# A change to a kernel

A Trainium2 kernel in raw Bass. Each change is traced through the code before it is run; then its result is given, and at the end why.

## The inputs

From the reference program:

~~~python
kernel_name = 'mk_decoder_preln_d1_seqx_r4_86ef7a'
~~~

The reference program's inputs, by name, type and shape:

~~~text
x: float32 [16, 128, 1024]
ctx_4096: float32 [16, 128, 1024]
L0_attn_weight_qkv: float32 [6144, 1024]
L0_attn_weight_proj: float32 [1024, 4096]
L0_xattn_Wq: float32 [1024, 1024]
L0_xattn_bq: float32 [1024]
L0_xattn_Wk: float32 [1024, 1024]
L0_xattn_bk: float32 [1024]
L0_xattn_Wv: float32 [1024, 1024]
L0_xattn_bv: float32 [1024]
L0_xattn_interference: float32 [16, 4, 4]
L0_xattn_amp: float32 [1]
L0_xattn_Wo: float32 [1024, 1024]
L0_xattn_bo: float32 [1024]
L0_ffn_U_top: float32 [1024, 64]
L0_ffn_S_top: float32 [64]
L0_ffn_Vh_top: float32 [64, 1024]
L0_ffn_U_tail: float32 [1024, 960]
L0_ffn_S_tail: float32 [960]
L0_ffn_Vh_tail: float32 [960, 1024]
L0_ffn_U_tail_r: float32 [1024, 4]
L0_ffn_S_tail_r: float32 [4]
L0_ffn_Vh_tail_r: float32 [4, 1024]
L0_ffn_alpha: float32 [64]
L0_ffn_beta: float32 [64]
L0_ffn_D: float32 [4]
L0_ffn_R: float32 [4, 4]
L0_ffn_bias: float32 [1024]
~~~

## The kernel

This version passes the check below. Parts that the changes do not touch are left out, as marked.

~~~python
import numpy as np
import concourse.bass as bass
from concourse import mybir
from contextlib import ExitStack
F32 = mybir.dt.float32
F32R = mybir.dt.float32r
ALU = mybir.AluOpType
ACT = mybir.ActivationFunctionType
AX = mybir.AxisListType
P = 128
D = 1024
KC = D // P
HALF = 512
TOKENS = 2048
TILES = 4
BT = TILES * P
BLOCKS = TOKENS // BT
EPS = 1e-5
MASKED = -1e30
SEQ = 16
KVH = 8
QPG = 4
HD = 128
# ... lines 24 to 29 stand in the diff
MS = 4
# ... lines 31 to 38 stand in the diff
        nc.tensor.matmul(out, ah, bl, start=False, stop=False)
        ins = nc.tensor.matmul(out, al, bh, start=False, stop=(last and i == len(parts) - 1))
    return ins
def tile_of(array, index):
    return array[bass.ds(index, 1)].rearrange("a p n -> (a p) n")
class Constants:
    IDENT_READY = 4
    MASKS_READY = 8
    def __init__(self, nc, ctx, sems, ident, causal_t, coef, bias_qkv, eps, b_nat, inter_rows, inter_all, amp_col, s_sb, s_all, alpha, beta):
        def sb(name, shape):
            return ctx.enter_context(nc.sbuf_tensor(f"set_{name}", shape, F32))
        def sem(name):
            return sems.enter_context(nc.semaphore(f"set_{name}"))
        self.nc, self.ident, self.causal_t, self.coef = nc, ident, causal_t, coef
        self.bias_qkv, self.eps = bias_qkv, eps
        self.b_nat, self.inter_rows, self.inter_all, self.amp_col = b_nat, inter_rows, inter_all, amp_col
        self.s_sb, self.s_all, self.alpha, self.beta = s_sb, s_all, alpha, beta
        self.ab = sb("ab", [R_TOP, 2])
        self.mix = sb("mix", [P, CH, P])
        self.same_i = sb("same_i", [P, CH, MS, 2, MS])
        self.inter = sb("inter", [P, CH, MS])
        self.amp = sb("amp", [P, 1])
        self.amp01 = sb("amp01", [P, 1])
        self.same_hd = sb("same_hd", [P, 2 * DK])
        self.same_m = sb("same_m", [P, MS])
        self.mix_rows = sb("mix_rows", [P, CH, MS])
        self.bias_raw = sb("bias_raw", [P, CH, 3])
        self.causal = sb("causal", [P, P])
        self.small_loaded = sem("small_loaded")
        self.masks_built = sem("masks_built")
        self.steps = sem("steps")
        self.bias_mixed = sem("bias_mixed")
    def load(self, sp):
        sp.dma_start(self.inter[:], self.inter_rows).then_inc(self.small_loaded, 16)
        sp.dma_start(self.amp[:], self.amp_col).then_inc(self.small_loaded, 16)
        sp.dma_start(self.bias_raw[:], self.b_nat).then_inc(self.small_loaded, 16)
        sp.dma_start(self.coef[:], self.inter_all).then_inc(self.small_loaded, 16)
        sp.dma_start(self.s_sb[:], self.s_all).then_inc(self.small_loaded, 16)
        sp.dma_start(self.ab[:, 0:1], self.alpha).then_inc(self.small_loaded, 16)
        sp.dma_start(self.ab[:, 1:2], self.beta).then_inc(self.small_loaded, 16)
    def masks(self, pool):
        masks_built, ident, causal, same_hd = self.masks_built, self.ident, self.causal, self.same_hd
# ... lines 81 to 136 left out
    def bias(self, pe, bias_ps):
        pe.wait_ge(self.steps, self.MIX_READY)
        pe.wait_ge(self.small_loaded, 112)
        for c in range(CH):
            ins = self.nc.tensor.matmul(bias_ps[:, c * 3:c * 3 + 3], self.mix[:, c], self.bias_raw[:, c],
                                        start=True, stop=True)
        ins.then_inc(self.bias_mixed, 1)
    def take_bias(self, dve, bias_ps, s_masked):
        dve.wait_ge(self.bias_mixed, 1)
        self.nc.vector.tensor_copy(self.bias_qkv[:].rearrange("p c w -> p (c w)"), bias_ps[:, 0:CH * 3]
# ... lines 147 to 166 stand in the diff
        self.moments_done = sem("moments_done")
        self.std_done = sem("std_done")
        self.rstd_done = sem("rstd_done")
        self.normal = sem("normal")
        self.turned = sem("turned")
        self.hi_done = sem("hi_done")
        self.lo_done = sem("lo_done")
    def moments(self, dve, b, tiles=range(TILES)):
        nc = self.nc
        for t in tiles:
            dve.wait_ge(self.loaded[t], b * 16 + 16)
# ... lines 178 to 186 left out
    def prepare(self, act, function, i):
        self.nc.scalar.activation(self.table[:, i:i + 1], self.eps[:], function)
# ... lines 189 to 201 left out
        t, half = r // 2, r % 2
# ... lines 203 to 208 left out
        t, half = r // 2, r % 2
        return a[:, 4 * half:4 * half + 4, t * P:(t + 1) * P]
    def high(self, act, b, r, bank):
        act.wait_ge(self.turned, b * self.GROUPS + (r + 1))
        self.nc.scalar.activation(self.part(self.xh, r), bank[:].rearrange("p (k n) -> p k n", k=4), ACT.Copy
                                  ).then_inc(self.hi_done, 1)
# ... lines 215 to 219 left out
    def __init__(self, b, g, par, proj=True, attn=True, nxt=True, next_g=None, cross=False, norm=False,
                 steady=True):
        self.b, self.g, self.par = b, g, par
        self.n = b * 8 + g
        self.m = self.n + (-1)
        self.proj, self.attn = proj, attn
        self.nxt = nxt
        self.next_g = g + 1 if next_g is None else next_g
        self.cross = cross
        self.norm = norm
        self.steady = steady
        self.splits = attn and not steady
        self.attn_g = 7 if cross else g + (-1)
        self.attn_b = b + (-1) if cross else b
def unrolled(first_block, step):
    first_block()
    step(Step(0, 0, 0, attn=False, steady=False))
    for b in range(BLOCKS):
        last = b == BLOCKS - 1
        for g in range(1, 7):
            step(Step(b, g, g % 2, steady=not last))
        if not last:
            step(Step(b, 7, 1, next_g=0, norm=True))
            step(Step(b + 1, 0, 0, cross=True))
# ... lines 244 to 250 stand in the diff
        def sb(name, shape, dt=F32):
            return ctx.enter_context(nc.sbuf_tensor(name, shape, dt))
        def bank(name):
# ... lines 254 to 260 stand in the diff
        ph, pl = (a[:].rearrange("p (h r) n -> p h (r n)", h=QPG) for a in halves)
        last_ph, last_pl = (a[:].rearrange("p (h r) n -> p h (r n)", h=QPG) for a in (ln.xh, ln.xl))
        kT = sb("sa_kT", [P, 2, BT])
        qT = sb("sa_qT", [P, 2, QPG, BT])
        vT = sb("sa_vT", [P, BT])
# ... lines 266 to 273 left out
        oh = sb("sa_oh", [P, TILES, QPG * P], F32R)
        ol = sb("sa_ol", [P, TILES, QPG * P], F32R)
        raw = sb("sa_raw", [P, D])
        term = sb("sa_term", [P, HALF])
        foldh = sb("sa_foldh", [P, D], F32R)
        foldl = sb("sa_foldl", [P, D], F32R)
        mixed = f32(foldl[:])
        consts = Constants(nc, ctx, sems, ident, causal_t, coef, bias_qkv, eps, **small_inputs)
        u_ps = [bank(f"sa_u{i}") for i in range(2)]
        pr_ps = [bank(f"sa_pr{i}") for i in range(2)]
        s_ps, v_ps = bank("sa_s"), bank("sa_vt")
        o_ps = [bank(f"sa_o{i}") for i in range(2)]
        turn_ps = [s_ps, o_ps[0], o_ps[1], v_ps]
        wraw_loaded = [sem(f"sa_wraw_loaded{i}") for i in range(3)]
        praw_loaded = [sem(f"sa_praw_loaded{i}") for i in range(QPG)]
        acc_loaded = [sem(f"sa_acc_loaded{t}") for t in range(TILES)]
        x1_stored = [sem(f"sa_x1_stored{t}") for t in range(TILES)]
# ... lines 291 to 293 left out
        p_split = sem("sa_p_split")
# ... lines 295 to 301 left out
        exp_done = sem("sa_exp_done")
# ... lines 303 to 308 left out
        pr_done = sem("sa_pr_done")
        pr_free = sem("sa_pr_free")
        raw_loaded = sem("sa_raw_loaded")
# ... lines 312 to 317 stand in the diff
        fold_stored = sem("sa_fold_stored")
        HEAD_MIXES = 2 * MS - 1
        MIXES = 2 * HEAD_MIXES
        FOLDS = 3 * CH
        last_oh, last_ol = (a[:, 1:3].rearrange("p a (t x) -> p (a t) x", t=TILES // 2) for a in (wh, wl))
        def quad_part(a, q):
# ... lines 324 to 331 stand in the diff
        @block.sync
        def _(sp):
            def weights(g, n, u):
                sp.wait_ge(w_split, n * U + (u + 1))
                sp.dma_start(wraw[:, u % 3], tile_of(wqkv, g * U + u)).then_inc(wraw_loaded[u % 3], 16)
            def load_x(b):
                for t in range(TILES):
                    sp.dma_start(ln.x[:, t], tile_of(x_rows, b * TILES + t)).then_inc(ln.loaded[t], 16)
            def load_acc(b):
                for t in range(TILES):
                    sp.dma_start(acc[:, t], tile_of(x_rows, b * TILES + t)).then_inc(acc_loaded[t], 16)
# ... lines 343 to 349 left out
            def first_weights(u):
                sp.wait_ge(fold_stored, 32 * (FOLDS + 1))
                first = CH * [1, 0, 2][u]
                sp.dma_start(f32(wh[:, u]), tile_of(w_folded_hi, first)).then_inc(next_w_loaded[u], 16)
                sp.dma_start(f32(wl[:, u]), tile_of(w_folded_lo, first)).then_inc(next_w_loaded[u], 16)
            def load_factor(s, i):
                if s.splits:
                    sp.wait_ge(fold_split, tile_number(s, i))
                    sp.dma_start(raw[:], tile_of(factors[i], s.attn_g)).then_inc(raw_loaded, 16)
            def store_factor(s, i):
                if s.splits:
                    sp.wait_ge(fold_split, tile_number(s, i + 1))
                    sp.dma_start(tile_of(factors_hi[i], s.attn_g), f32(foldh[:])).then_inc(fold_stored, 16)
                    sp.dma_start(tile_of(factors_lo[i], s.attn_g), f32(foldl[:])).then_inc(fold_stored, 16)
            def step(s):
# ... lines 365 to 375 stand in the diff
                if s.proj:
                    for h in range(QPG):
                        sp.wait_ge(p_split, s.n * QPG + (h + 1))
                        sp.dma_start(praw[:, h], tile_of(wproj, s.g * QPG + h)).then_inc(praw_loaded[h], 16)
# ... lines 380 to 392 left out
                if s.steady:
                    sp.wait_ge(fold_split, s.m + 1)
                    sp.dma_start(tile_of(w_folded_hi, s.m), f32(foldh[:])).then_inc(fold_stored, 16)
                    sp.dma_start(tile_of(w_folded_lo, s.m), f32(foldl[:])).then_inc(fold_stored, 16)
                if s.proj and not s.attn:
                    load_acc(0)
                if s.cross or not s.proj:
                    for t in range(TILES):
                        if t == TILES - 1 and not s.proj:
                            store_factor(s, 1)
                        sp.wait_ge(pr_free, s.m * PR + (2 * t + 4))
                        sp.dma_start(tile_of(x1, s.attn_b * TILES + t), acc[:, t]).then_inc(x1_stored[t], 16)
                if s.cross:
                    for t in range(TILES):
# ... lines 407 to 415 stand in the diff
        @block.gpsimd
        def _(pool):
            pool.sem_inc(w_split, 3)
            pool.sem_inc(p_split, QPG)
            pool.sem_inc(mix_steps, MIXES)
            consts.masks(pool)
            def weights(n, u):
                pool.wait_ge(w_hi, n * U + (u + 1))
                nc.gpsimd.tensor_tensor(wl[:, u % 3], wraw[:, u % 3], f32(wh[:, u % 3]), ALU.subtract
                                        ).then_inc(w_split, 1)
# ... lines 426 to 605 left out
        def _(act):
            act.sem_inc(u_copied, 2)
            act.sem_inc(fold_stored, 32)
            def weights(n, u):
# ... lines 610 to 620 stand in the diff
                dst = [kT[:, s.par], vT[:]] + [qT[:, s.par, h] for h in range(QPG)]
                def copy_unit(u):
                    if not s.proj:
                        return
                    act.wait_ge(u_done, n * U + (u + 1))
                    nc.scalar.activation(dst[u], u_ps[u % 2][:], ACT.Copy).then_inc(u_copied, 1)
# ... lines 627 to 798 left out
class CrossStep:
    def __init__(self, n):
        self.n, self.m = n, n - 1
        self.b, self.g = n // CH, n % CH
        self.proj = n < BLOCKS * CH
        self.attn = n > 0
        self.attn_b, self.attn_g = self.m // CH, self.m % CH
        self.next = n + 1 < BLOCKS * CH
        self.next_g = (self.g + 1) % CH
        self.more = self.proj and self.b < BLOCKS - 1
        self.first = self.g == 0 and self.proj
# ... lines 810 to 817 stand in the diff
    PAIRS = SLOTS // 2
    PC = P // PAIRS
# ... lines 820 to 825 stand in the diff
    DP = 32
    SH = SLOTS // 2
    VW = 2 * (DK + DP)
    with ExitStack() as ctx:
        def sb(name, shape, dt=F32):
            return ctx.enter_context(nc.sbuf_tensor(name, shape, dt))
        def psum(name, cols=HALF):
# ... lines 833 to 839 stand in the diff
        craw = sb("ca_craw", [P, BT])
# ... lines 841 to 843 left out
        kh = sb("ca_kh", [P, BT], F32R)
        kl = sb("ca_kl", [P, BT], F32R)
        qh = sb("ca_qh", [P, BT], F32R)
        ql = sb("ca_ql", [P, BT], F32R)
        kstack = sb("ca_kstack", [PARTS * PC, PAIRS, 2, BT], F32R)
        qstack = sb("ca_qstack", [PARTS * PC, PAIRS, BT], F32R)
        vT = sb("ca_vT", [P, BT])
        v = sb("ca_v", [P, TILES * PAIRS, VW])
# ... lines 852 to 855 left out
        total = sb("ca_total", [P, 2, SLOTS])
        inv = sb("ca_inv", [P, 2, SLOTS])
        oh = sb("ca_oh", [P, 2, P], F32R)
        ol = sb("ca_ol", [P, 2, P], F32R)
        u_ps = [psum(f"ca_u{i}") for i in range(2)]
        s_ps = psum("ca_s", 2 * HALF)
        t_ps = psum("ca_t", 2 * HALF)
        o_ps = psum("ca_o_ps")
        x_ps = psum("ca_x")
        acc_loaded = [sem(f"ca_acc_loaded{t}") for t in range(TILES)]
# ... lines 866 to 872 left out
        u_hi = sem("ca_u_hi")
        u_free = sem("ca_u_free")
        v_turned = sem("ca_v_turned")
        v_placed = sem("ca_v_placed")
        k_hi_stored = sem("ca_k_hi_stored")
        k_lo_stored = sem("ca_k_lo_stored")
        q_hi_stored = sem("ca_q_hi_stored")
        q_lo_stored = sem("ca_q_lo_stored")
        cleared = sem("ca_cleared")
        k_stacked = sem("ca_k_stacked")
        q_stacked = sem("ca_q_stacked")
# ... lines 884 to 886 left out
        exp_done = sem("ca_exp_done")
# ... lines 888 to 895 left out
        pr_done = sem("ca_pr_done")
        x_free = sem("ca_x_free")
# ... lines 898 to 903 stand in the diff
            return o_ps if (t, half) == (TILES - 1, 1) else x_ps
        def turn_bank(i, b):
            if b and i < EARLY:
                return o_ps[:]
# ... lines 908 to 913 stand in the diff
                first = CH * WHICH[u]
                sp.dma_start(f32(wh[:, u]), tile_of(w_folded_hi, g + first)).then_inc(w_loaded[u], 16)
                sp.dma_start(f32(wl[:, u]), tile_of(w_folded_lo, g + first)).then_inc(w_loaded[u], 16)
            def next_weights(s, u):
                if s.next:
                    sp.wait_ge(u_done, s.n * U + 1 + unit_order(s.n, u))
                    weights(u, s.next_g)
            def load(b, dst, sem_of_tile, ts):
                for t in ts:
                    sp.dma_start(dst[:, t], tile_of(x1_by_i, b * TILES + t)).then_inc(sem_of_tile[t], 16)
# ... lines 924 to 926 left out
            def stack_keys(a, part):
                by_slot = part.rearrange("(r w d) n -> w d r n", w=2, d=DK)
                for w in range(2):
                    rows = slice(a * PC + w * DK, a * PC + (w + 1) * DK)
                    sp.dma_start(f32(kstack[rows, :, w]), by_slot[w]).then_inc(k_stacked, 16)
            def stack_queries(a, part):
                sp.dma_start(f32(qstack[a * PC:(a + 1) * PC]), part.rearrange("(r p) n -> p r n", p=PC)
                             ).then_inc(q_stacked, 16)
            def store_x2(s, t):
                sp.wait_ge(x_free, s.m * PR + (2 * t + 3))
                sp.dma_start(tile_of(x2, s.attn_b * TILES + t), acc[:, t]).then_inc(x2_stored[t], 16)
            def load_out(s):
                sp.wait_ge(ow_split, s.n + 1)
                sp.dma_start(owraw[:], tile_of(wo, s.g)).then_inc(owraw_loaded, 16)
# ... lines 941 to 947 stand in the diff
                    next_weights(STEPS[s.m], 2)
                if after_closing:
                    store_x2(STEPS[s.m], TILES - 1)
                if s.more:
                    load_context(s.b + 1, s.g)
                if s.proj:
                    if s.attn:
                        load_out(s)
                    if after_closing:
                        load_acc(s.b, 1)
# ... lines 958 to 1003 stand in the diff
                        store_x2(s, 1)
                        load_acc(s.b, 0)
# ... lines 1006 to 1041 left out
        def _(pe):
            pe.sem_inc(pr_done, 1)
            def turn_x(b, i, m):
                r = TURNS[i]
                t, half = r // 2, r % 2
                bank = turn_bank(i, b)
# ... lines 1048 to 1055 left out
                else:
                    pe.wait_ge(x_free, m * PR + (i - EARLY))
                for k in range(4):
                    ins = nc.tensor.transpose(bank[:, k * P:(k + 1) * P],
                                              ln.x[:, t, (4 * half + k) * P:(4 * half + k + 1) * P], ident[:])
# ... lines 1061 to 1067 stand in the diff
                            pe.wait_ge(w_loaded[u], n * 32 + 32)
                            pe.wait_ge(u_free, n * U + 1 + unit_order(n, u))
                        if u == 0 and s.first:
                            pe.wait_ge(c_split, s.b * KC + (k + 1))
                        if u == 1 and s.first and k % 4 == 0:
# ... lines 1073 to 1077 left out
                        ins = three_passes(nc, u_ps[(n * U + unit_order(n, u)) % 2][:],
                                           [(wh[:, u, k * P:(k + 1) * P], wl[:, u, k * P:(k + 1) * P], bh, bl)],
                                           first=k == 0, last=k == KC - 1)
# ... lines 1081 to 1088 left out
                def turn_v():
                    if not s.attn:
                        return
                    pe.wait_ge(u_free, n * U + 2)
                    pe.wait_ge(probsT_ready, m * TILES + 1)
                    for t in range(TILES):
                        ins = nc.tensor.transpose(t_ps[:, t * P:(t + 1) * P], vT[:, t * P:(t + 1) * P], ident[:])
                    ins.then_inc(v_turned, 1)
                def scores(t):
                    if not s.attn:
# ... lines 1099 to 1105 stand in the diff
                                               kstack[:, r, :, t * P:(t + 1) * P], start=True, stop=True)
                    ins.then_inc(s_done, 1)
                def turn_probs(t):
# ... lines 1109 to 1114 left out
                    for j in range(SLOTS):
                        ins = nc.tensor.transpose(t_ps[:, j * P:(j + 1) * P], probs[:, t % 2, j], ident[:])
                    ins.then_inc(probs_turned, 1)
# ... lines 1118 to 1202 left out
        def _(act):
            act.sem_inc(probsT_ready, 1)
            act.sem_inc(exp_done, 2)
# ... lines 1206 to 1209 left out
            def high_x(b, i):
                act.wait_ge(ln.turned, b * ln.GROUPS + (i + 1))
                nc.scalar.activation(ln.part(ln.xh, TURNS[i]), turn_bank(i, b).rearrange("p (k n) -> p k n", k=4),
                                     ACT.Copy).then_inc(ln.hi_done, 1)
            def step(s):
                n, m = s.n, s.m
# ... lines 1216 to 1224 stand in the diff
                                         bias=bias_qkv[:, s.g, w:w + 1]).then_inc(u_hi, 1)
                def out_weights():
                    if not s.attn:
                        return
                    act.wait_ge(pr_done, m * PR + 1)
# ... lines 1230 to 1260 left out
                if not s.attn:
                    ln.prepare(act, ACT.Sqrt, 0)
                    ln.deviations(act, 0)
                    ln.prepare(act, ACT.Exp, 1)
# ... lines 1265 to 1270 stand in the diff
                high_now(2)
                exps(0, 0)
# ... lines 1273 to 1300 left out
        def _(dve):
# ... lines 1302 to 1309 left out
            def step(s):
# ... lines 1311 to 1449 left out
                add_projected(3, 0)
                next_normal(1)
# ... lines 1452 to 1458 stand in the diff
        def sb(name, shape, dt=F32):
# ... lines 1460 to 1471 stand in the diff
        v_rows = sb("ff_vrows", [STACK, D])
        v_stack = sb("ff_vstack", [STACK, D], F32R)
        d_stack = sb("ff_dstack", [STACK, D], F32R)
        bias_sb = sb("ff_bias", [P, D])
        weh = sb("ff_weh", [P, KC, D], F32R)
        wel = sb("ff_wel", [P, KC, D], F32R)
        banks = [ctx.enter_context(nc.psum_tensor(f"ff_ps{i}", [P, HALF], F32)) for i in range(8)]
# ... lines 1479 to 1491 stand in the diff
        s_steps = sem("ff_s_steps")
        delta_mm = sem("ff_delta_mm")
# ... lines 1494 to 1512 left out
        def _(sp):
# ... lines 1514 to 1516 left out
            sp.wait_ge(cleared, 2)
# ... lines 1518 to 1527 stand in the diff
                sp.wait_ge(x2_stored[t], 16 * BLOCKS)
            for t in range(TILES):
                sp.dma_start(ln.x[:, t], x2[t]).then_inc(ln.loaded[t], 16)
            for k in range(KC):
                sp.wait_ge(v_used, k + 1)
                sp.dma_start(f32(vh_sb[:, k]), v_hi[k, :, HALF:D]).then_inc(v_loaded[k // 2], 16)
                sp.dma_start(f32(vl_sb[:, k]), v_lo[k, :, HALF:D]).then_inc(v_loaded[k // 2], 16)
            def load_acc(b, t):
                sp.wait_ge(stored[t], b * 16 + STORED)
                sp.dma_start(acc[:, t], tile_of(x2, b * TILES + t)).then_inc(acc_loaded[t], 16)
# ... lines 1538 to 1540 left out
            with sp.Fori(0, BLOCKS - 1) as b:
# ... lines 1542 to 1548 left out
                load_acc(b, 3)
            for t in range(TILES):
                load_acc(BLOCKS - 1, t)
# ... lines 1552 to 1565 stand in the diff
                    ic, half = (first + w) // 2, w % 2
# ... lines 1567 to 1586 stand in the diff
            for k in range(KC):
                pe.wait_ge(v_loaded[k // 2], 64)
                factors(8, k, range(8))
# ... lines 1590 to 1595 left out
            def project(b, t):
                pe.wait_ge(ln.lo_done, b * ln.GROUPS + (2 * t + 2))
                for half in range(2):
                    use = 2 * t + half
                    pe.wait_ge(y_free, b * YB + (use + 1))
                    cols = slice(half * HALF, (half + 1) * HALF)
# ... lines 1602 to 1624 left out
            def high(b, *rs):
                for r in rs:
                    ln.high(act, b, r, turn_ps[r % 4])
# ... lines 1628 to 1715 left out
def decoder_layer(nc, a, out):
    x1 = nc.dram_tensor("x1", (TOKENS // P, P, D), F32, kind="Internal").ap()
    x2 = nc.dram_tensor("x2", (TOKENS // P, P, D), F32, kind="Internal").ap()
    w_folded_hi = nc.dram_tensor("w_folded_hi", (3 * CH, P, D), F32, kind="Internal").ap()
    w_folded_lo = nc.dram_tensor("w_folded_lo", (3 * CH, P, D), F32, kind="Internal").ap()
    k_parts = nc.dram_tensor("k_parts", (2, P, BT), F32, kind="Internal").ap()
    q_parts = nc.dram_tensor("q_parts", (2, P, BT), F32, kind="Internal").ap()
    u_hi, u_lo, v_hi, v_lo = [nc.dram_tensor(name, (KC, P, D), F32, kind="Internal").ap()
                              for name in ("u_hi", "u_lo", "v_hi", "v_lo")]
    with ExitStack() as sems, ExitStack() as ctx:
        def sb(name, shape, stack=ctx, dt=F32):
            return stack.enter_context(nc.sbuf_tensor(name, shape, dt))
        ident = sb("ident", [P, P])
# ... lines 1729 to 1734 stand in the diff
            causal_t = sb("causal_t", [P, QW], first_phases)
            s_sb = sb("s_sb", [P, KC], first_phases)
            coef = sb("coef", [P, CH, MS, 2, MS], first_phases)
            small_inputs = {"b_nat": a["b_nat"], "inter_rows": a["inter_rows"], "inter_all": a["inter_all"],
                            "amp_col": a["amp_col"], "s_sb": s_sb, "s_all": a["s_all"], "alpha": a["alpha"],
# ... lines 1740 to 1752 stand in the diff
    g = {}
    g["x_rows"] = c(np.transpose(i["x"], (1, 0, 2))).reshape(TOKENS // P, P, D)
    w = i["L0_attn_weight_qkv"].reshape(KVH, QPG + 2, HD, KC, P)[:, [QPG, QPG + 1] + list(range(QPG))]
    g["wqkv"] = c(np.transpose(w, (0, 1, 4, 3, 2))).reshape(KVH * (QPG + 2), P, D)
    g["wproj"] = c(i["L0_attn_weight_proj"].T).reshape(KVH * QPG, P, D)
# ... lines 1758 to 1765 left out
    ctx = np.transpose(i["ctx_4096"].reshape(BLOCKS, BT, KC, P), (0, 2, 3, 1))
# ... lines 1767 to 1793 left out
~~~

## The check

Each version is built for the chip and then run in the instruction-level simulator with its race detector on. The run must end, and the outputs must be finite and agree with the reference within bounds. A version can fail by a data race, a semaphore race, a deadlock, NaN or inf, wrong values, a read of memory that it has not written, or a refusal by the build. The simulator fills memory that was never written with NaN and refuses most reads of bytes that still belong to an earlier tile. The race detector takes semaphore waits and drains, with what follows from them, as order. Queue order serves between TensorE's matmuls and transposes, except in the row-tile case below; on another engine it does not order a compute instruction's write after an earlier compute instruction's read, whatever the distance. It also counts as data races, when nothing orders them, two engines on one PSUM bank and 32-partition quadrant, reads included; two matmuls from different row tiles of one tiling mode into one bank and quadrant; and two Pool instructions in which different Q7 cores both read or both write the same 16 partitions, the cores being counted from each operand's start partition. A wait on an engine's compute instruction covers its earlier compute instructions. Most reads of SBUF or PSUM bytes last written under another tensor's name are refused, padding included.

## Change 1, to the kernel above

~~~diff
--- before.py
+++ after.py
@@ -24,6 +24,7 @@
 SELF_SCALE = 1.0 / HD ** 0.5
 QW = 32
 QUADS = P // QW
+EARLY_ROWS = P - P // BLOCKS
 CH = D // P
 SLOTS = 8
 DK = 16
@@ -31,8 +32,23 @@
 CROSS_SCALE = 1.0 / DK ** 0.5
 R_TOP = 64
 R_INT = 4
+AHEAD = 3
+IN_TAIL = 7
+U_GROUP = [0, 1, 2, 3, 3, 4, 4, 5]
+TAIL = {1: (0, 0), 2: (0, 1), 3: (1, 0), 4: (1, 1), 7: (2, 0), 9: (2, 1), 10: (3, 0), 12: (3, 1), 13: (4, 0), 15: (4, 1),
+        17: (5, 0), 18: (5, 1), 19: (6, 0), 20: (6, 1), 21: (0, 2), 22: (0, 3), 23: (1, 2)}
 def f32(ap):
     return ap.bitcast(F32)
+def factor_part(shared, k):
+    three, token_halves = shared
+    if k < AHEAD:
+        return [a[:, k] for a in three]
+    return [a[:].rearrange("p (h r) n -> p h (r n)", r=2)[:, k - AHEAD] for a in token_halves]
+def factor_pass(nc, out, v_halves, u_halves, k, w, first, last=False):
+    rows = slice((w // 2) * P, (w // 2 + 1) * P)
+    cols = slice((w % 2) * HALF, (w % 2 + 1) * HALF)
+    return three_passes(nc, out, [(v_halves[0][:, k, rows], v_halves[1][:, k, rows],
+                                   u_halves[0][:, cols], u_halves[1][:, cols])], first=first, last=last)
 def three_passes(nc, out, parts, first=True, last=True):
     for i, (ah, al, bh, bl) in enumerate(parts):
         nc.tensor.matmul(out, ah, bh, start=(first and i == 0), stop=False)
@@ -147,20 +163,20 @@
                                    ).then_inc(s_masked, 1)
 class NormBuffers:
     GROUPS = 2 * TILES
-    def __init__(self, nc, ctx, sems, tag, eps, offset=None, halves=None):
+    def __init__(self, nc, ctx, sems, tag, eps, x, halves, offset=None):
         self.nc, self.eps, self.offset = nc, eps, offset
         def sb(name, shape, dt=F32):
             return ctx.enter_context(nc.sbuf_tensor(f"{tag}_{name}", shape, dt))
         def sem(name):
             return sems.enter_context(nc.semaphore(f"{tag}_{name}"))
-        self.x = sb("x", [P, TILES, D])
+        self.x = x
         self.stats = sb("stats", [P, TILES, 12])
         self.mv = sb("mv", [P, TILES, 2])
         self.std = sb("std", [P, TILES])
         self.idle = sb("idle", [P, 1])
         self.table = sb("table", [P, 2])
         self.rstd = sb("rstd", [P, TILES])
-        self.xh, self.xl = halves or (sb("xh", [P, KC, BT], F32R), sb("xl", [P, KC, BT], F32R))
+        self.xh, self.xl = halves
         self.loaded = [sem(f"x_loaded{t}") for t in range(TILES)]
         self.offset_added = sem("offset_added") if offset is not None else None
         self.stats_done = sem("stats_done")
@@ -244,7 +260,8 @@
     step(Step(BLOCKS - 1, 7, 1, nxt=False, steady=False))
     step(Step(BLOCKS - 1, 8, 0, proj=False, nxt=False, steady=False))
 def self_attention_phase(nc, sems, ident, causal_t, coef, bias_qkv, eps, small_inputs, x_rows, wqkv, wproj, w_turned, w_folded_hi, w_folded_lo, x1,
-                         s_sb, factors, factors_hi, factors_lo, halves, wh, wl, ctxT, next_w_loaded):
+                         s_sb, factors, factors_hi, factors_lo, tokens, token_halves, halves, wh, wl, ctxT,
+                         next_w_loaded):
     U = 2 + QPG
     PR = TILES * 2
     with ExitStack() as ctx:
@@ -254,7 +271,7 @@
             return ctx.enter_context(nc.psum_tensor(name, [P, HALF], F32))
         def sem(name):
             return sems.enter_context(nc.semaphore(name))
-        ln = NormBuffers(nc, ctx, sems, "sa_ln", eps)
+        ln = NormBuffers(nc, ctx, sems, "sa_ln", eps, tokens, token_halves)
         acc = sb("sa_acc", [P, TILES, D])
         wraw = sb("sa_wraw", [P, 3, D])
         praw = sb("sa_praw", [P, QPG, D])
@@ -312,6 +329,7 @@
         mix_steps = sem("sa_mix_steps")
         raw_scaled = sem("sa_raw_scaled")
         context_loaded = sem("sa_context_loaded")
+        tokens_early = sem("sa_tokens_early")
         context_hi = sem("sa_context_hi")
         fold_hi = sem("sa_fold_hi")
         fold_split = sem("sa_fold_split")
@@ -324,8 +342,9 @@
             return a.rearrange("p t (h q n) -> p (t h) q n", q=QUADS, n=QW)[:, :, q]
         def quad_bank(q):
             return turn_ps[q][:].rearrange("p (k n) -> p k n", n=QW)
+        x1_by_i = x1.rearrange("t p n -> (t p) n").rearrange("(j i) n -> i j n", i=SEQ)
         def raw_context(k):
-            return ln.x[:, k // 2, (k % 2) * HALF:(k % 2 + 1) * HALF]
+            return praw[:, k // 2, (k % 2) * HALF:(k % 2 + 1) * HALF]
         def tile_number(s, i):
             return s.m * 2 + (i - FOLDS)
         block = ctx.enter_context(nc.Block())
@@ -365,11 +384,16 @@
                 load_factor(s, 0)
                 if s.proj and not s.nxt:
                     sp.wait_ge(ln.turned, BLOCKS * ln.GROUPS)
-                    for k in range(KC):
-                        sp.dma_start(raw_context(k), tile_of(ctxT, k)).then_inc(context_loaded, 16)
+                    for t in range(TILES):
+                        sp.wait_ge(x1_stored[t], 16 * (BLOCKS - 1))
+                    for t in range(TILES):
+                        sp.dma_start(tokens[0:EARLY_ROWS, t], tile_of(x1_by_i, t)[0:EARLY_ROWS]).then_inc(tokens_early, 16)
                 if not s.proj:
                     sp.wait_ge(u_done, s.n * U)
                     first_weights(0)
+                    for k in range(KC):
+                        sp.wait_ge(p_split, s.n * QPG + (k // 2 + 1))
+                        sp.dma_start(raw_context(k), tile_of(ctxT, k)).then_inc(context_loaded, 16)
                 if s.steady:
                     sp.wait_ge(mix_steps, s.m * MIXES + MIXES)
                     sp.dma_start(raw[:], tile_of(w_turned, s.m)).then_inc(raw_loaded, 16)
@@ -407,9 +431,7 @@
                         sp.wait_ge(x1_stored[t], s.b * 16)
                         sp.dma_start(acc[:, t], tile_of(x_rows, s.b * TILES + t)).then_inc(acc_loaded[t], 16)
             unrolled(first_block, step)
-            sp.wait_ge(pr_done, BLOCKS * 8 * PR + 1)
-            first_weights(2)
-            first_weights(1)
+            sp.wait_ge(tokens_early, 16 * TILES)
             for t in range(TILES):
                 sp.wait_ge(x1_stored[t], 16 * BLOCKS)
             sp.wait_ge(fold_stored, 32 * (FOLDS + 2 * KC + 1))
@@ -610,11 +632,15 @@
                 act.wait_ge(wraw_loaded[u % 3], n * 32 + (16 * (u // 3) + 16))
                 nc.scalar.activation(wh[:, u % 3], wraw[:, u % 3], ACT.Copy).then_inc(w_hi, 1)
             def first_block():
-                for u in range(3):
-                    weights(0, u)
                 act.wait_ge(consts.steps, 1)
+                ln.prepare(act, ACT.Sqrt, 0)
+                weights(0, 0)
                 ln.deviations(act, 0)
-                for r in range(8):
+                weights(0, 1)
+                for r in range(4):
+                    ln.high(act, 0, r, turn_ps[r % 4])
+                weights(0, 2)
+                for r in range(4, 8):
                     ln.high(act, 0, r, turn_ps[r % 4])
             def step(s):
                 n, m = s.n, s.m
@@ -810,8 +836,8 @@
         self.closing = self.attn and self.attn_g == CH - 1
         self.last = self.g == CH - 1 and self.more
 def cross_attention_phase(nc, sems, ident, bias_qkv, eps, x1, ctxT, w_folded_hi, w_folded_lo, wo, k_parts, q_parts,
-                          x2, x2_stored, context_halves, wh, wl, uf_hi, uf_lo, vf_hi, vf_lo, ahead_loaded,
-                          w_loaded):
+                          x2, x2_stored, tokens, token_halves, context_halves, wh, wl, uf_hi, uf_lo, vf_hi, vf_lo, ahead_loaded,
+                          u_loaded, w_loaded):
     PR = TILES * 2
     U = 3
     WHICH = [1, 0, 2]
@@ -820,6 +846,7 @@
     PARTS = 3
     KSTACK = 16 * PARTS * 2
     QSTACK = 16 * PARTS
+    QPLACED = QSTACK * PAIRS
     STEPS = [CrossStep(n) for n in range(BLOCKS * CH + 1)]
     TURNS = [0, 2, 4, 6, 1, 3, 5, 7]
     EARLY = 2
@@ -833,7 +860,7 @@
             return ctx.enter_context(nc.psum_tensor(name, [P, cols], F32))
         def sem(name):
             return sems.enter_context(nc.semaphore(name))
-        ln = NormBuffers(nc, ctx, sems, "ca_ln", eps)
+        ln = NormBuffers(nc, ctx, sems, "ca_ln", eps, tokens, token_halves)
         acc = sb("ca_acc", [P, TILES, D])
         ch = [context_halves[0], sb("ca_ch", [P, KC, BT], F32R)]
         cl = [context_halves[1], sb("ca_cl", [P, KC, BT], F32R)]
@@ -898,6 +925,8 @@
         x1_by_i = x1.rearrange("t p n -> (t p) n").rearrange("(j i) n -> i j n", i=SEQ)
         block = ctx.enter_context(nc.Block())
         first_banks = [x_ps[:], o_ps[:], s_ps[:, 0:HALF], s_ps[:, HALF:2 * HALF], t_ps[:, 0:HALF], t_ps[:, HALF:2 * HALF]]
+        shared = ((wh, wl), token_halves)
+        tail_banks = [u_ps[0][:], u_ps[1][:], s_ps[:, 0:HALF], s_ps[:, HALF:2 * HALF]]
         def unit_order(n, u):
             return u if n else [0, 2, 1][u]
         def pr_bank(t, half):
@@ -908,6 +937,10 @@
             if b:
                 return [x_ps, o_ps][i % 2][:]
             return first_banks[i % len(first_banks)]
+        def place_queries(queue, a, part):
+            for r in range(PAIRS):
+                queue.dma_start(f32(qstack[a * PC:(a + 1) * PC, r]), f32(part[r * PC:(r + 1) * PC])
+                                ).then_inc(q_stacked, 16)
         @block.sync
         def _(sp):
             def weights(u, g):
@@ -941,7 +974,10 @@
             def load_acc(b, t):
                 sp.wait_ge(x2_stored[t], b * 16)
                 load(b, acc, acc_loaded, [t])
-            load(0, ln.x, ln.loaded, range(TILES))
+            for t in range(TILES):
+                sp.dma_start(tokens[EARLY_ROWS:P, t], tile_of(x1_by_i, t)[EARLY_ROWS:P]).then_inc(ln.loaded[t], 16)
+            weights(2, 0)
+            weights(1, 0)
             for s in STEPS:
                 after_closing = s.n > CH and s.g == 1
                 if s.attn and s.proj:
@@ -958,46 +994,55 @@
                     next_weights(s, 0)
                     sp.wait_ge(u_hi, s.n * 2 + 1)
                     sp.dma_start(k_parts[0], f32(kh[:])).then_inc(k_hi_stored, 16)
+                    if after_closing:
+                        load_acc(s.b, 2)
                     sp.wait_ge(u_free, s.n * U + 3)
                     sp.dma_start(k_parts[1], f32(kl[:])).then_inc(k_lo_stored, 16)
                     if after_closing:
-                        load_acc(s.b, 2)
+                        load_acc(s.b, 3)
                     if s.attn:
                         sp.wait_ge(s_done, s.m * TILES + TILES)
+                        sp.wait_ge(k_hi_stored, s.n * 16 + 16)
+                        stack_keys(0, k_parts[0])
+                        sp.wait_ge(u_hi, s.n * 2 + 2)
+                        sp.dma_start(q_parts[0], f32(qh[:])).then_inc(q_hi_stored, 16)
+                        stack_keys(2, k_parts[0])
+                        sp.wait_ge(u_free, s.n * U + 4)
+                        sp.dma_start(q_parts[1], f32(ql[:])).then_inc(q_lo_stored, 16)
+                        sp.wait_ge(k_lo_stored, s.n * 16 + 16)
+                        stack_keys(1, k_parts[1])
+                        sp.wait_ge(q_hi_stored, s.n * 16)
+                        stack_queries(0, q_parts[0])
+                        stack_queries(1, q_parts[0])
+                        sp.wait_ge(q_lo_stored, s.n * 16)
+                        stack_queries(2, q_parts[1])
                     else:
                         sp.wait_ge(cleared, 1)
-                    sp.wait_ge(k_hi_stored, s.n * 16 + 16)
-                    stack_keys(0, k_parts[0])
-                    if after_closing:
-                        load_acc(s.b, 3)
-                    sp.wait_ge(u_hi, s.n * 2 + 2)
-                    sp.dma_start(q_parts[0], f32(qh[:])).then_inc(q_hi_stored, 16)
-                    stack_keys(2, k_parts[0])
-                    sp.wait_ge(u_free, s.n * U + 3 + unit_order(s.n, 1))
-                    sp.dma_start(q_parts[1], f32(ql[:])).then_inc(q_lo_stored, 16)
-                    sp.wait_ge(k_lo_stored, s.n * 16 + 16)
-                    stack_keys(1, k_parts[1])
-                    sp.wait_ge(q_hi_stored, s.n * 16 + 16)
-                    stack_queries(0, q_parts[0])
-                    stack_queries(1, q_parts[0])
-                    sp.wait_ge(q_lo_stored, s.n * 16 + 16)
-                    stack_queries(2, q_parts[1])
+                        sp.wait_ge(k_hi_stored, 16)
+                        stack_keys(0, k_parts[0])
+                        stack_keys(2, k_parts[0])
+                        sp.wait_ge(k_lo_stored, 16)
+                        stack_keys(1, k_parts[1])
+                        sp.wait_ge(u_hi, 2)
+                        place_queries(sp, 1, qh)
+                        sp.wait_ge(u_free, 5)
+                        place_queries(sp, 2, ql)
                     if not s.attn:
                         load_out(s)
                         load(0, acc, acc_loaded, range(TILES))
                     next_weights(s, 1)
-                if s.more and 1 <= s.g <= TILES:
+                if s.more and s.g in (0, 2, 3, 4):
                     sp.wait_ge(ln.turned, s.b * ln.GROUPS + ln.GROUPS)
-                    load(s.b + 1, ln.x, ln.loaded, [s.g - 1])
+                    load(s.b + 1, ln.x, ln.loaded, [max(s.g - 1, 0)])
                 if s.b == BLOCKS - 1 and 1 <= s.g <= KC // 2:
                     for k in (2 * s.g - 2, 2 * s.g - 1):
                         for half, part in zip(context_halves, (vf_hi, vf_lo)):
                             sp.dma_start(f32(half[:, k]), part[k, :, 0:HALF]).then_inc(ahead_loaded, 16)
                 if not s.proj:
                     sp.wait_ge(u_done, s.n * U)
-                    for k in range(U):
-                        sp.dma_start(f32(wh[:, k]), uf_hi[k]).then_inc(ahead_loaded, 16)
-                        sp.dma_start(f32(wl[:, k]), uf_lo[k]).then_inc(ahead_loaded, 16)
+                    for k in range(IN_TAIL):
+                        for half, part in zip(factor_part(shared, k), (uf_hi, uf_lo)):
+                            sp.dma_start(f32(half), part[k]).then_inc(u_loaded[U_GROUP[k]], 16)
                 if s.closing:
                     if s.proj:
                         store_x2(s, 0)
@@ -1061,7 +1106,18 @@
                 ins.then_inc(ln.turned, 1)
             def step(s):
                 n, m = s.n, s.m
+                def factor_pieces(numbers):
+                    for k, w in [TAIL[i] for i in numbers if i in TAIL]:
+                        pe.wait_ge(ahead_loaded, 16 * 2 * KC)
+                        pe.wait_ge(u_loaded[U_GROUP[k]], 32 * U_GROUP.count(U_GROUP[k]))
+                        if k == 0 and w < 2:
+                            pe.wait_ge(u_free, n * U + 2)
+                        elif k == 0:
+                            pe.wait_ge(exp_done, (m * TILES + TILES) * 2 + 2)
+                        factor_pass(nc, tail_banks[w], context_halves, factor_part(shared, k), k, w, first=k == 0)
                 def pieces(*numbers):
+                    if not s.proj:
+                        factor_pieces(numbers)
                     for i in numbers if s.proj else ():
                         u, k = i // KC, i % KC
                         if k == 0:
@@ -1099,7 +1155,7 @@
                         return
                     if t == 0:
                         pe.wait_ge(k_stacked, n * KSTACK)
-                        pe.wait_ge(q_stacked, n * QSTACK)
+                        pe.wait_ge(q_stacked, QPLACED + m * QSTACK)
                     pe.wait_ge(exp_done, (m * TILES + t) * 2 + 2)
                     for r in range(PAIRS):
                         ins = nc.tensor.matmul(s_ps[:, r * 2 * P:(r + 1) * 2 * P], qstack[:, r, t * P:(t + 1) * P],
@@ -1216,9 +1272,14 @@
                 def high_unit(u, dst, hi_stored, lo_stored):
                     if not s.proj:
                         return
-                    if s.attn:
+                    if s.attn and u == 0:
                         act.wait_ge(hi_stored, n * 16)
                         act.wait_ge(lo_stored, n * 16)
+                    elif s.attn and m == 0:
+                        act.wait_ge(q_stacked, QPLACED)
+                    elif s.attn:
+                        act.wait_ge(hi_stored, m * 16)
+                        act.wait_ge(lo_stored, m * 16)
                     act.wait_ge(u_done, n * U + 1 + unit_order(n, u))
                     w = WHICH[u]
                     nc.scalar.activation(dst[:], u_ps[(n * U + unit_order(n, u)) % 2][:], ACT.Identity,
@@ -1265,6 +1326,8 @@
                     high_unit(0, kh, k_hi_stored, k_lo_stored)
                     high_now(*range(ln.GROUPS))
                     high_unit(1, qh, q_hi_stored, q_lo_stored)
+                    act.wait_ge(u_hi, 2)
+                    place_queries(act, 0, qh)
                     context_high(1, 0)
                     return
                 out_weights()
@@ -1452,7 +1515,7 @@
                 add_projected(3, 1)
             for s in STEPS:
                 step(s)
-def ffn_phase(nc, sems, ident, eps, x2, x2_stored, halves, u_first, bo, v_hi, v_lo, u_hi, u_lo, ahead_loaded,
+def ffn_phase(nc, sems, ident, eps, x2, x2_stored, tokens, token_halves, halves, u_first, bo, v_hi, v_lo, u_hi, u_lo, ahead_loaded, u_loaded,
               u_rT, vh_r, s_r, d_r, r_mat, bias, out):
     STACK = 3 * 32
     with ExitStack() as ctx:
@@ -1460,12 +1523,10 @@
             return ctx.enter_context(nc.sbuf_tensor(name, shape, dt))
         def sem(name):
             return sems.enter_context(nc.semaphore(name))
-        AHEAD = 3
         bo_sb = sb("ff_bo", [P, D])
-        ln = NormBuffers(nc, ctx, sems, "ff_ln", eps, offset=bo_sb, halves=halves)
+        ln = NormBuffers(nc, ctx, sems, "ff_ln", eps, tokens, halves, offset=bo_sb)
         acc = sb("ff_acc", [P, TILES, D])
-        uh_rest = sb("ff_uh", [P, KC - AHEAD, D], F32R)
-        ul_rest = sb("ff_ul", [P, KC - AHEAD, D], F32R)
+        u_rest = [sb(f"ff_u{part}", [P, D], F32R) for part in "hl"]
         small = sb("ff_small", [R_INT, 2])
         urT_sb = sb("ff_urT", [R_INT, D])
         r_cols = sb("ff_r", [R_INT, STACK])
@@ -1479,13 +1540,12 @@
         turn_ps, y_ps = banks[0:4], banks[4:8]
         vh_sb, vl_sb = halves
         def u_part(k):
-            if k < AHEAD:
-                return u_first[0][:, k], u_first[1][:, k]
-            return uh_rest[:, k - AHEAD], ul_rest[:, k - AHEAD]
+            if k < IN_TAIL:
+                return factor_part((u_first, token_halves), k)
+            return [a[:] for a in u_rest]
         cleared = sem("ff_cleared")
         small_loaded = sem("ff_small_loaded")
         biases_loaded = sem("ff_biases_loaded")
-        u_loaded = [sem(f"ff_u_loaded{i}") for i in range(KC - AHEAD)]
         v_loaded = [sem(f"ff_v_loaded{i}") for i in range(KC // 2)]
         v_used = sem("ff_v_used")
         acc_loaded = [sem(f"ff_acc_loaded{t}") for t in range(TILES)]
@@ -1518,10 +1578,9 @@
             for i in range(3):
                 sp.dma_start(r_cols[:, 32 * i:32 * i + R_INT], r_mat).then_inc(small_loaded, 16)
                 sp.dma_start(v_rows[32 * i:32 * i + R_INT], vh_r).then_inc(small_loaded, 16)
-            for k in range(AHEAD, KC):
-                uh, ul = u_part(k)
-                sp.dma_start(f32(uh), u_hi[k]).then_inc(u_loaded[k - AHEAD], 16)
-                sp.dma_start(f32(ul), u_lo[k]).then_inc(u_loaded[k - AHEAD], 16)
+            for k in range(IN_TAIL, KC):
+                for half, part in zip(u_part(k), (u_hi, u_lo)):
+                    sp.dma_start(f32(half), part[k]).then_inc(u_loaded[U_GROUP[k]], 16)
             sp.dma_start(bo_sb[:], bo).then_inc(biases_loaded, 16)
             sp.dma_start(bias_sb[:], bias).then_inc(biases_loaded, 16)
             for t in range(TILES):
@@ -1552,14 +1611,12 @@
         @block.tensor
         def _(pe):
             def factors(first, k, ws):
-                uh, ul = u_part(k)
                 for w in ws:
-                    cols = slice((w % 2) * HALF, (w % 2 + 1) * HALF)
-                    rows = slice((w // 2) * P, (w // 2 + 1) * P)
+                    if first == 0 and (k, w) in TAIL.values():
+                        continue
                     if k == 0 and first:
                         pe.wait_ge(we_split, w + 1)
-                    ins = three_passes(nc, banks[w][:], [(vh_sb[:, k, rows], vl_sb[:, k, rows], uh[:, cols], ul[:, cols])],
-                                       first=k == 0, last=False)
+                    ins = factor_pass(nc, banks[w][:], halves, u_part(k), k, w, first=k == 0)
                 return ins
             def deltas(first):
                 for w in range(8):
@@ -1567,20 +1624,23 @@
                     nc.tensor.matmul(banks[w][:], v_stack[:, ic * P:(ic + 1) * P],
                                      d_stack[:, half * HALF:(half + 1) * HALF], start=False, stop=True
                                      ).then_inc(we_done, 1)
-            pe.wait_ge(ahead_loaded, 16 * (2 * KC + 2 * AHEAD))
-            factors(0, 0, range(6))
+            pe.wait_ge(ahead_loaded, 16 * 2 * KC)
+            for k in range(AHEAD):
+                pe.wait_ge(u_loaded[U_GROUP[k]], 32 * U_GROUP.count(U_GROUP[k]))
+                factors(0, k, (2, 3, 4, 5))
             pe.wait_ge(s_steps, DELTA_PARTS)
             for half in range(2):
                 ins = nc.tensor.matmul(banks[6 + half][0:STACK, :], r_cols[:], urT_sb[:, half * HALF:(half + 1) * HALF],
                                        start=True, stop=True)
             ins.then_inc(delta_mm, 1)
-            factors(0, 1, range(6))
+            for k in range(AHEAD, IN_TAIL):
+                pe.wait_ge(u_loaded[U_GROUP[k]], 32 * U_GROUP.count(U_GROUP[k]))
+                factors(0, k, (2, 3, 4, 5))
             pe.wait_ge(stack_split, 2)
-            factors(0, 0, (6, 7)).then_inc(v_used, 1)
-            factors(0, 1, (6, 7)).then_inc(v_used, 1)
-            for k in range(2, KC):
-                if k >= AHEAD:
-                    pe.wait_ge(u_loaded[k - AHEAD], 32)
+            for k in range(IN_TAIL):
+                factors(0, k, (6, 7)).then_inc(v_used, 1)
+            for k in range(IN_TAIL, KC):
+                pe.wait_ge(u_loaded[U_GROUP[k]], 32 * U_GROUP.count(U_GROUP[k]))
                 factors(0, k, range(8)).then_inc(v_used, 1)
             pe.wait_ge(stack_split, 3)
             deltas(0)
@@ -1729,6 +1789,8 @@
         bias_qkv = sb("bias_qkv", [P, CH, 3])
         eps = sb("eps", [P, 1])
         halves = [sb(f"halves_{part}", [P, KC, BT], dt=F32R) for part in "hl"]
+        token_halves = [sb(f"token_halves_{part}", [P, KC, BT], dt=F32R) for part in "hl"]
+        tokens = sb("tokens", [P, TILES, D])
         wh, wl = [sb(f"three_w{part}", [P, 3, D], dt=F32R) for part in "hl"]
         next_w_loaded = [sems.enter_context(nc.semaphore(f"next_w_loaded{u}")) for u in range(3)]
         with ExitStack() as first_phases:
@@ -1740,13 +1802,15 @@
                             "beta": a["beta"]}
             self_attention_phase(nc, sems, ident, causal_t, coef, bias_qkv, eps, small_inputs, a["x_rows"], a["wqkv"], a["wproj"],
                                  a["w_turned"], w_folded_hi, w_folded_lo, x1, s_sb, (a["uT"], a["vh"]),
-                                 (u_hi, v_hi), (u_lo, v_lo), halves, wh, wl, a["ctxT"], next_w_loaded)
+                                 (u_hi, v_hi), (u_lo, v_lo), tokens, token_halves, halves, wh, wl, a["ctxT"],
+                                 next_w_loaded)
         ahead_loaded = sems.enter_context(nc.semaphore("ahead_loaded"))
+        u_loaded = [sems.enter_context(nc.semaphore(f"u_loaded{k}")) for k in range(max(U_GROUP) + 1)]
         x2_stored = [sems.enter_context(nc.semaphore(f"x2_stored{t}")) for t in range(TILES)]
         cross_attention_phase(nc, sems, ident, bias_qkv, eps, x1, a["ctxT"], w_folded_hi, w_folded_lo, a["wo"],
-                              k_parts, q_parts, x2, x2_stored, halves, wh, wl, u_hi, u_lo, v_hi, v_lo, ahead_loaded,
-                              next_w_loaded)
-        ffn_phase(nc, sems, ident, eps, x2, x2_stored, halves, (wh, wl), a["bo"], v_hi, v_lo, u_hi, u_lo, ahead_loaded,
+                              k_parts, q_parts, x2, x2_stored, tokens, token_halves, halves, wh, wl, u_hi, u_lo, v_hi, v_lo, ahead_loaded,
+                              u_loaded, next_w_loaded)
+        ffn_phase(nc, sems, ident, eps, x2, x2_stored, tokens, token_halves, halves, (wh, wl), a["bo"], v_hi, v_lo, u_hi, u_lo, ahead_loaded, u_loaded,
                   a["u_rT"], a["vh_r"], a["s_r"], a["d_r"], a["r_mat"], a["ffn_bias"], out)
 def layouts(i):
     c = np.ascontiguousarray
~~~

### Trace

1. Diff in order.
- Constants: `EARLY_ROWS = 128 - 128//4 = 96`, `AHEAD`, `IN_TAIL=7`, `U_GROUP`, `TAIL`; helpers `factor_part`, `factor_pass`.
- `NormBuffers` takes `x` and `halves` from outside.
- Self phase: `ln.x` is `tokens`, `xh/xl` are `token_halves`; `raw_context` moves to `praw`; new `tokens_early`; context loads move to the non-proj step; `first_weights(2)`, `(1)` and their `pr_done` wait go; ACT `first_block` is reordered.
- Cross phase: the last 32 token rows and weights 2, 1 are loaded; step-0 queries go SBUF to SBUF; `q_*_stored` and `q_stacked` counts change; acc and token loads move; seven u factors are loaded; PE factor passes run in the last step.
- FFN: `u_rest` holds only k=7, and the factor loops skip `TAIL`.
- Top level: persistent `token_halves`, `tokens`, `u_loaded`.

2. Space. `tokens` is 16 KiB and `token_halves` 32 KiB per partition. The self and cross phases held the same 48 KiB under `sa_ln` and `ca_ln`. FFN had x 16 KiB plus 2·5·4 = 40 KiB of u; now it has 16 + 32 + 2·4 = 56 KiB, the same. No growth. Semaphores grow by two (`tokens_early`, six `u_loaded` for five); the total is not printed.

3. Early token rows. `tile_of(x1_by_i, t)[0:96]` reads tokens j·16+t, j<96, so at most 1523, inside blocks 0 to 2 (1536 tokens). Each `x1_stored[t]` is awaited at 48, the three stores before block 3's. Block 3 writes other rows. Is `tokens` still being read? `ln.turned >= 32` covers all transposes, which follow the normalisation. SP ends with `tokens_early >= 64`. Cross then loads rows 96..127 with `ln.loaded[t]` +16, matching `b * 16 + 16`. Both parts are written under the name `tokens`.

4. Context in `praw`. `p_split` starts at 4 and gains 4 for each proj step's `praw`, 132 after the split of that from n=31. At n=32 the waits are `128 + k//2 + 1`, so k=7 needs 132, exactly the split of `praw[:,3]` from n=31. Slices are `k//2` in 0..3, halves of 1024: in bounds. Can the consumer sit in step 31 and block SP? Its lines are left out. The target `halves` is also `ph/pl`, which step 31's projection still reads, and `last_ph` exists for step 32; that is consistent with a consumer in step 32, but it is not shown.

5. Weights. `first_weights(u)` and cross `weights(u,0)` read rows 8, 0, 16 for u=0, 1, 2: `CH*[1,0,2][u]` equals `CH*WHICH[u]`. Both add 32 to the same semaphore. Slots 1 and 2 are `last_oh` storage; loading in the next phase comes after the block that reads them. The stronger wait `fold_stored >= 32*(FOLDS+2*KC+1)` stands at the end of the self phase.

6. ACT `first_block`. `consts.steps >= 1` stood before `deviations` already, and that uses `eps`; `prepare` reads `eps` after the same wait. Could `weights(0,2)` after four `high` calls cycle? `turned` for r<4 needs transposes and the DVE normalisation, and the low part reads PSUM, so it is not on GpSimd. None of the printed lines makes these need `w_hi` 3.

7. Step-0 queries. `place_queries` issues 4 DMAs of 16 per part, 3 parts: 192 = `QPLACED` = 48·4. Row r·32+p goes to `qstack[a*32+p, r]`, as `(r p) n -> p r n` did. Parts 0 and 1 are qh and 2 is ql, as before. `u_hi >= 2` covers qh; `u_free >= 5` is the old `0+3+unit_order(0,1)=5`, so ql is written. ACT places part 0 after its own `u_hi` wait. `cleared` is not awaited there; qstack's 96 rows are all overwritten, and whether the clear touches it is in left-out lines.

8. Reuse of qh/ql. At n=1 ACT waits `q_stacked >= 192` before rewriting qh. Could step 1's stack DMAs fill that count? They follow `s_done >= 4` and `u_hi >= 4`, so no. PE scores at n=1 want 192, at n=2 240, at n=32 192+31·48, one group of 48 per step 1..31. `q_hi_stored` gets 16 per step from n=1: SP waits `n*16`, ACT at n=2 waits 16. k still counts from step 0: `n*16+16` and `n*16`. Before `q_parts` is rewritten, `s_done` for step n implies the previous reads through PE's `q_stacked` wait.

9. Moved loads. Token tile `max(g-1,0)` for g in (0,2,3,4) gives 0,1,2,3, once each. At g=0 SP has already passed `next_weights(s,1)`, whose `u_done` for the query unit needs every turned group; no cycle at `ln.turned`. `load_acc(b,2)` and `(b,3)` still wait on `x2_stored[t] >= b*16`, so moving them is harmless.

10. u loads in the tail. After `u_done >= 96` PE has finished with wh, wl, xh, xl. k=0..2 go to wh/wl, k=3..6 to pairs (0,1)..(6,7) of `token_halves`: 1024 columns each. Groups 3 and 4 receive 64, and `32*count` is 64. `ahead_loaded` now gets 4·2·2·16 = 256 = `16*2*KC`.

11. Tail passes. w=0,1 use `u_ps`, waiting `u_free >= 32*3+2 = 98` = 2+96, all units copied out. w=2,3 use `s_ps` halves after `exp_done >= (127+1)*2+2 = 258` = 2+256. w=2 k=1 is piece 23, after k=0 in piece 21. The calls of `pieces` are left out; were 21 issued ahead of `scores(3)` it would hang, but 21 to 23 are the last numbers.

12. Carry into FFN. Cross PSUM order is u0, u1, s (2 banks), t (2), o, x: eight banks. FFN allocates `ff_ps0..7`, so tail bank w is `banks[w]`. The Trainium skill says the bits and data persist in physical PSUM and a matmul without `first_mm` adds where the bit is set. Is the first `start=False` on `ff_ps0` a read under another name? The printed rule speaks of reads; every later engine read follows writes by `ff_ps` matmuls over the whole bank. How the simulator treats the add itself is not shown.

13. FFN coverage. w=0,1: k 0..6 in TAIL, k=7 in `range(8)`. w=2: (0),(1) in TAIL, 2..6 in the loops. w=3: (0) in TAIL. w=4,5: k 0..6 in loops, each starting at k=0. w=6,7: after `stack_split 2`. `v_used` reaches 7+1=8, and each increment follows all six earlier w of its k. The second pass has `first=8`, so nothing is skipped, and all u parts stay resident.

14. Weighing. Counts, shapes and reuse all close. The riskiest access is the accumulation carried across PSUM names, closed by equal bank order and untouched bits; next is the unseen context consumer. The forecast is a pass.

Verdict before the run: it passes the check (chance of passing: 75 in 100).

### Result

The version read memory that it had not written, or went out of bounds.

~~~text
RuntimeError: Attempt to read data for psum tensor ff_ps3 (id: 18) accessed memory that's potentially conflicting with
  - ca_s (line 860, 
~~~

## Trying a fix

The message, cut after `line 860, `, refuses a read through `ff_ps3` of bytes that belong to `ca_s`. In FFN, `factors(0, k, (2, 3, 4, 5))` skips w=2 and w=3 at k=0, and w=2 at k=1, because `TAIL` holds them. The pair (1, 3) is not in `TAIL`, so it is the first matmul that adds to a carried sum: `first=k == 0` makes it `start=False` on `banks[3]`. That sum was begun under `ca_s`. Step 12 left the add's treatment open; the add counts as a read. `TAIL` and the skip set this off. `banks[0]`, `banks[1]` and `banks[2]` have the same slip. The repair here keeps one tensor name over both phases; allocating the tail banks above them preserves the carried accumulation, while restarting the sums would lose it.

~~~diff
--- before.py
+++ after.py
@@ -838,5 +838,5 @@
 def cross_attention_phase(nc, sems, ident, bias_qkv, eps, x1, ctxT, w_folded_hi, w_folded_lo, wo, k_parts, q_parts,
                           x2, x2_stored, tokens, token_halves, context_halves, wh, wl, uf_hi, uf_lo, vf_hi, vf_lo, ahead_loaded,
-                          u_loaded, w_loaded):
+                          u_loaded, w_loaded, u_ps, s_ps):
     PR = TILES * 2
     U = 3
@@ -885,6 +885,4 @@
         oh = sb("ca_oh", [P, 2, P], F32R)
         ol = sb("ca_ol", [P, 2, P], F32R)
-        u_ps = [psum(f"ca_u{i}") for i in range(2)]
-        s_ps = psum("ca_s", 2 * HALF)
         t_ps = psum("ca_t", 2 * HALF)
         o_ps = psum("ca_o_ps")
@@ -1517,5 +1515,5 @@
                 step(s)
 def ffn_phase(nc, sems, ident, eps, x2, x2_stored, tokens, token_halves, halves, u_first, bo, v_hi, v_lo, u_hi, u_lo, ahead_loaded, u_loaded,
-              u_rT, vh_r, s_r, d_r, r_mat, bias, out):
+              u_rT, vh_r, s_r, d_r, r_mat, bias, out, carried_banks):
     STACK = 3 * 32
     with ExitStack() as ctx:
@@ -1537,5 +1535,5 @@
         weh = sb("ff_weh", [P, KC, D], F32R)
         wel = sb("ff_wel", [P, KC, D], F32R)
-        banks = [ctx.enter_context(nc.psum_tensor(f"ff_ps{i}", [P, HALF], F32)) for i in range(8)]
+        banks = carried_banks + [ctx.enter_context(nc.psum_tensor(f"ff_ps{i}", [P, HALF], F32)) for i in range(4, 8)]
         turn_ps, y_ps = banks[0:4], banks[4:8]
         vh_sb, vl_sb = halves
@@ -1806,11 +1804,14 @@
                                  next_w_loaded)
         ahead_loaded = sems.enter_context(nc.semaphore("ahead_loaded"))
+        u_ps = [ctx.enter_context(nc.psum_tensor(f"ca_u{i}", [P, HALF], F32)) for i in range(2)]
+        s_ps = ctx.enter_context(nc.psum_tensor("ca_s", [P, 2 * HALF], F32))
+        carried_banks = [u_ps[0][:], u_ps[1][:], s_ps[:, 0:HALF], s_ps[:, HALF:2 * HALF]]
         u_loaded = [sems.enter_context(nc.semaphore(f"u_loaded{k}")) for k in range(max(U_GROUP) + 1)]
         x2_stored = [sems.enter_context(nc.semaphore(f"x2_stored{t}")) for t in range(TILES)]
         cross_attention_phase(nc, sems, ident, bias_qkv, eps, x1, a["ctxT"], w_folded_hi, w_folded_lo, a["wo"],
                               k_parts, q_parts, x2, x2_stored, tokens, token_halves, halves, wh, wl, u_hi, u_lo, v_hi, v_lo, ahead_loaded,
-                              u_loaded, next_w_loaded)
+                              u_loaded, next_w_loaded, u_ps, s_ps)
         ffn_phase(nc, sems, ident, eps, x2, x2_stored, tokens, token_halves, halves, (wh, wl), a["bo"], v_hi, v_lo, u_hi, u_lo, ahead_loaded, u_loaded,
-                  a["u_rT"], a["vh_r"], a["s_r"], a["d_r"], a["r_mat"], a["ffn_bias"], out)
+                  a["u_rT"], a["vh_r"], a["s_r"], a["d_r"], a["r_mat"], a["ffn_bias"], out, carried_banks)
 def layouts(i):
     c = np.ascontiguousarray
~~~

The four carried banks keep the names `ca_u0`, `ca_u1` and `ca_s` through FFN, so every `start=False` add meets its own tensor. They are allocated after the self phase has released its banks; each later phase still totals eight. Two risks remain: `banks[0:4]` are now access patterns, which the left-out FFN lines must accept, and a race or wrong sum beyond the first refusal could show. Both seem less likely than a pass. Chance of passing: 80 in 100.

The patched version passed the check.

The run confirms that one tensor name over both phases removes the refusal and that the outputs agree with the reference; the patched version was not run on a chip. The FFN now adds to the tensors in which the tail began its sums, so the carry no longer rests on two allocations meeting. If the banks already coincided, the same matmuls go to the same banks as before, and the patch changes only the names that the check sees. No wait is added, and the tail passes and their skip stay. `banks[0]`, `banks[1]` and `banks[2]` are mended by the same hunks.

## Why change 1 failed

The check refuses a read of bytes last written under another tensor's name; an accumulating matmul consumes the old sum, so it counts. Before the change the factor sum in each FFN bank was begun in FFN itself, by a `first=k == 0` pass at k=0.

A chip would likely be unharmed (not run). By the Trainium skill's PSUM page, data and `has_written` bits belong to physical PSUM; if the banks coincide, as the allocation order suggests, the sum is the intended one.

The trace in hindsight. Step 12 went wrong. It reached the place, asking "Is the first `start=False` on `ff_ps0` a read under another name?", then answered that "The printed rule speaks of reads" and looked at later engine reads, leaving the simulator's treatment of the add unknown. The flag semantics that the step itself cited say that the old data is added, so the old bytes are consumed under the new name.

It also picked a bank that comes late: `ff_ps0` is first touched at k=7. The coverage list in step 13, which holds, gives w=3 only `(0)` in the tail and so leads to the earlier access.

Step 14 called the item closed "by equal bank order and untouched bits". That argues about arithmetic in the banks and does not meet a check on names. The trace named the risk but still forecast a pass, and the patched version showed no second fault behind it.

To carry over. When a change carries an open PSUM accumulation from one phase into another, check that the same tensor name is used on both sides: a `start=False` matmul that adds to a carried sum consumes the old bytes, and this checker refuses them under a new name even if the bank is the same.
